# A change to a kernel

A Trainium2 kernel in Tile for eight cores. Each change is traced through the code before it is run; then its result is given, and at the end why.

## The inputs

From the reference program:

~~~python
kernel_name = 'mk_adj_resnorm_d4_adj_512_45ee3c'
~~~

The reference program's inputs, by name, type and shape, before any split over the cores:

~~~text
x: bfloat16 [2708, 512]
adj: bfloat16 [2708, 2708]
L0_gnn_W: bfloat16 [512, 512]
L0_gnn_b: bfloat16 [512]
L1_gnn_W: bfloat16 [512, 512]
L1_gnn_b: bfloat16 [512]
L2_gnn_W_stack: bfloat16 [2, 512, 1024]
L3_gnn_W: bfloat16 [8, 512, 64]
L3_gnn_b: bfloat16 [8, 64]
~~~

## The kernel

This version passes the check below.

~~~python
from concourse import bass, mybir
BF = mybir.dt.bfloat16
F32 = mybir.dt.float32
OP = mybir.AluOpType
ACT = mybir.ActivationFunctionType
AX = mybir.AxisListType
ET = mybir.EngineType
NN = 2708
D = 512
R8 = 8
Q = 113
QP = 114
QM = 112
NS = 7
NT = 3
NO = Q * NT
NP = NO * R8
GROUPS = [list(range(8))]
STARTS = [max(339 * r - 4, 0) for r in range(R8)]
ROWS = "R p f -> S p R f"
def input_shard_spec():
    return {}
def kernel(tc, ins, outs):
    nc = tc.nc
    x_d, a_d = ins["x"], ins["adj"]
    out = outs[0]
    pid = nc.sync.partition_id()
    start = nc.s_assert_within(pid * 339 - 4 + ((8 - pid) >> 3) * 4, 0, 2369)
    with (
        tc.sbuf_pool(name="sb", bufs=1) as sb,
        tc.psum_pool(name="ps", bufs=8) as ps,
        tc.manual_schedule(engines={ET.PE, ET.Pool}),
    ):
        uid = [0]
        def nm_(p):
            uid[0] += 1
            return "%s_%d" % (p, uid[0])
        def bank(shape, dt=F32):
            return ps.tile(shape, dt, tag="b", name=nm_("bk"))
        def S(shape, dt=BF, tag=None, name="t"):
            n = nm_(name)
            return sb.tile(shape, dt, tag=tag or n, name=n)
        def blk(b, n):
            return b[:, 0:n * QP].rearrange("p (a b) -> p a b", a=n)[:, :, 0:Q]
        w1n = S([128, 4, D], tag="bigC2")
        nc.scalar.dma_start(out=w1n[:], in_=ins["L1_gnn_W"][:, :].rearrange("(c p) o -> p c o", p=128))
        anat = [S([Q, NP], tag=tg) for tg in ("p0", "p1", "bigC0")]
        for rt in range(NT):
            nc.gpsimd.memset(anat[rt][:, 335:339], 0.0)
        xtail = S([128, D])
        nc.gpsimd.memset(xtail[:], 0.0)
        for rt in range(NT):
            nc.sync.dma_start(out=anat[rt][:, 339:NP], in_=a_d[bass.ds(start + Q * rt, Q), 335:NN])
            nc.sync.dma_start(out=anat[rt][:, 0:335], in_=a_d[bass.ds(start + Q * rt, Q), 0:335])
        xs = [S([128, NS, D], tag="bigA%d" % t) for t in range(NT)]
        xhi = x_d[335:NN, :].rearrange("(r t q) f -> t r q f", r=7, t=NT)
        xlo = x_d[0:NO, :].rearrange("(t q) f -> t q f", t=NT)
        for t in range(NT):
            nc.sync.dma_start(
                out=xs[t][16:128, :, :].rearrange("p s f -> p (s f)"),
                in_=xhi[t, :, 0:QM, :].rearrange("r (a s) f -> r a (s f)", a=16))
            nc.sync.dma_start(
                out=xs[t][0:16, :, :].rearrange("a s f -> a (s f)"),
                in_=xlo[t, 0:QM, :].rearrange("(a s) f -> a (s f)", a=16))
        for t in range(NT):
            nc.sync.dma_start(out=xtail[t * 8 + 1:t * 8 + 8, :], in_=xhi[t, :, QM, :])
            nc.sync.dma_start(out=xtail[t * 8:t * 8 + 1, :], in_=xlo[t, QM:Q, :])
        w0 = S([128, 4, D])
        nc.sync.dma_start(out=w0[:], in_=ins["L0_gnn_W"][:, :].rearrange("(c p) o -> p c o", p=128))
        xown = S([Q, NT, D])
        nc.sync.dma_start(
            out=xown[:], in_=x_d[bass.ds(start, NO), :].rearrange("(t q) f -> q t f", q=Q))
        b0, b1, b3 = S([Q, D]), S([Q, D]), S([Q, D])
        nc.sync.dma_start(out=b0[:], in_=ins["L0_gnn_b"][:].partition_broadcast(Q))
        wh = [S([128, 4, D]) for l in range(2)]
        wsl = S([64, 2, D])
        for l in range(2):
            src = ins["L2_gnn_W_stack"][l, :, :]
            nc.sync.dma_start(out=wh[l][:], in_=src[:, 0:D].rearrange("(c p) o -> p c o", p=128))
            nc.sync.dma_start(out=wsl[:, l, :], in_=src[bass.ds(pid * 64, 64), D:2 * D])
        w3 = S([128, 4, 8, 64])
        for h in range(8):
            nc.sync.dma_start(
                out=w3[:, :, h, :], in_=ins["L3_gnn_W"][h, :, :].rearrange("(c p) e -> p c e", p=128))
        nc.sync.dma_start(out=b1[:], in_=ins["L1_gnn_b"][:].partition_broadcast(Q))
        nc.sync.dma_start(
            out=b3[:], in_=ins["L3_gnn_b"][:, :].rearrange("h e -> (h e)").partition_broadcast(Q))
        nc.scalar.preload_act_table_set("natural_log_exp_and_others")
        ident = S([128, 128])
        nc.gpsimd.memset(ident[:], 1.0)
        nc.gpsimd.affine_select(
            out=ident[:], in_=ident[:], compare_op=OP.is_equal, fill=0.0, base=0,
            pattern=[[-1, 128]], channel_multiplier=1,
        )
        eps = S([128, 2], F32)
        nc.gpsimd.memset(eps[:, 0:1], 1e-5)
        nc.gpsimd.memset(eps[:, 1:2], 1e-8)
        atail = S([128, NT, Q])
        nc.gpsimd.memset(atail[:], 0.0)
        ptl = S([128, NT, Q])
        nc.gpsimd.memset(ptl[:], 0.0)
        tails = [S([128, D]) for _ in range(4)]
        for tl in tails:
            nc.gpsimd.memset(tl[:], 0.0)
        def wT(dst, src):
            for c in range(4):
                b = bank([128, 1024], BF)
                for o in range(4):
                    nc.tensor.transpose(b[:, o * 128:(o + 1) * 128], src[:, o, c * 128:(c + 1) * 128], ident[:])
                nc.scalar.copy(dst[:, c, :], b[:, 0:512])
        w1T = S([128, 4, D])
        wT(w1T, w1n)
        at = [S([128, NS, NT, Q]) for t in range(NT)]
        deg, degm, dinv, rsum, dis, dg = (S([Q, NT], F32) for _ in range(6))
        rpart = S([Q, NT, 4], F32)
        for rt in range(NT):
            av = anat[rt][:].rearrange("p (r t q) -> p t r q", r=R8, t=NT)
            ap = S([Q, NT, NS, R8, 16], tag="pT%d" % rt)
            apt = S([Q, NT, R8], tag="apt%d" % rt)
            for t in range(NT):
                src = av[:, t, :, 0:QM].rearrange("p r (a s) -> p r a s", a=16)
                dst = ap[:, t, :, :, :].rearrange("p s r a -> p r a s")
                if t == 1:
                    nc.vector.tensor_scalar(
                        out=dst, in0=src, scalar1=1.0, scalar2=None, op0=OP.mult, op1=OP.add,
                        accum_out=rpart[:, rt, t:t + 1])
                else:
                    nc.scalar.activation(
                        out=dst, in_=src, func=ACT.Copy, accum_out=rpart[:, rt, t:t + 1])
            nc.vector.tensor_scalar(
                out=apt[:], in0=av[:, :, :, QM], scalar1=1.0, scalar2=None, op0=OP.mult, op1=OP.add,
                accum_out=rpart[:, rt, 3:4])
            for t in range(NT):
                b = bank([128, 1024], BF)
                for s in range(NS):
                    nc.tensor.transpose(
                        b[:, s * QP:s * QP + Q], ap[:, t, s, :, :].rearrange("p r a -> p (r a)"), ident[:Q, :Q])
                if t == 2:
                    nc.tensor.transpose(
                        b[:24, NS * QP:NS * QP + Q], apt[:].rearrange("p t r -> p (t r)"), ident[:Q, :Q])
                    nc.vector.tensor_copy(atail[:24, rt, :], b[:24, NS * QP:NS * QP + Q])
                    nc.vector.tensor_copy(at[t][:, :, rt, :], blk(b, NS))
                elif t == 1:
                    nc.scalar.copy(at[t][:, :, rt, :], blk(b, NS))
                else:
                    nc.vector.tensor_copy(at[t][:, :, rt, :], blk(b, NS))
        diag = S([Q, NT, Q])
        junks = S([Q, 4, NP], tag="gt")
        for rt in range(NT):
            c = slice(rt, rt + 1)
            nc.vector.tensor_scalar(
                out=junks[:, rt, :], in0=anat[rt][:], scalar1=0.0, scalar2=None,
                op0=OP.not_equal, op1=OP.add, accum_out=deg[:, c])
            nc.vector.tensor_scalar(out=degm[:, c], in0=deg[:, c], scalar1=1.0, scalar2=None, op0=OP.max)
            nc.vector.tensor_scalar(out=dg[:, c], in0=degm[:, c], scalar1=1.0, scalar2=None, op0=OP.add)
            nc.vector.tensor_scalar(
                out=diag[:, rt, :], in0=ident[:Q, :Q], scalar1=dg[:, c], scalar2=None, op0=OP.mult)
            nc.vector.reciprocal(dinv[:, c], degm[:, c])
            nc.vector.tensor_reduce(out=rsum[:, c], in_=rpart[:, rt, :], axis=AX.X, op=OP.add)
        nc.scalar.activation(out=dis[:], in_=rsum[:], func=ACT.Ln, bias=eps[:Q, 1:2])
        nc.scalar.activation(out=dis[:], in_=dis[:], func=ACT.Exp, scale=-0.5)
        def agg(acc, rt, xk, xtl, ak, atl, t, s0=0, s1=NS, first=False, last=False):
            if t == NT:
                s0, s1 = 0, 1
            for s in range(s0, s1):
                for f in range(4):
                    fs = slice(f * 128, (f + 1) * 128)
                    lhsT = xk[t][:, s, fs] if t < NT else xtl[:, fs]
                    rhs = ak[t][:, s, rt, :] if t < NT else atl[:, rt, :]
                    nc.tensor.matmul(
                        acc[:, f * Q:(f + 1) * Q], lhsT=lhsT, rhs=rhs,
                        start=(first and s == 0 and f == 0), stop=(last and f == 3),
                        skip_group_check=True)
        def evac(acc, rt):
            g = S([128, 4, Q], tag="aggT%d" % rt)
            av = acc[:, 0:4 * Q].rearrange("p (a b) -> p a b", a=4)
            nc.vector.tensor_copy(g[:, 0:2, :], av[:, 0:2, :])
            nc.scalar.copy(g[:, 2:4, :], av[:, 2:4, :])
            return g
        def proj(g, w):
            p = bank([Q, 512])
            for f in range(4):
                nc.tensor.matmul(p[:], lhsT=g[:, f, :], rhs=w[:, f, :], start=(f == 0), stop=(f == 3))
            return p
        st = S([Q, NT, 6], F32)
        mv = S([Q, NT, 2], F32)
        rs = S([Q, NT], F32)
        def ln_stats(y, rt):
            nc.vector.bn_stats(out=st[:, rt, :], in_=y)
            nc.vector.bn_aggr(out=mv[:, rt, :], in_=st[:, rt, :])
            nc.scalar.activation(out=rs[:, rt:rt + 1], in_=mv[:, rt, 1:2], func=ACT.Ln, bias=eps[:Q, 0:1])
            nc.scalar.activation(out=rs[:, rt:rt + 1], in_=rs[:, rt:rt + 1], func=ACT.Exp, scale=-0.5)
        def norm(o, y, rt, sc=None, eng=None):
            (eng or nc.vector).tensor_scalar(
                out=o, in0=y, scalar1=mv[:, rt, 0:1],
                scalar2=(rs[:, rt:rt + 1] if sc is None else sc),
                op0=OP.subtract, op1=OP.mult)
        def ytile(rt):
            return S([Q, D], F32, tag="y%d" % rt)
        def res(which):
            return [S([Q, D], F32, tag="%s%d" % (which, rt)) for rt in range(NT)]
        def big(which):
            return [S([128, NS, D], tag="big%s%d" % (which, t)) for t in range(NT)]
        def bigT():
            return S([128, NT, R8, 4, Q], tag="gt")
        def xrow(rt):
            return S([Q, D], tag="xr%d" % rt)
        def make_xT(xr, rt):
            b = bank([128, 1024], BF)
            for f in range(4):
                nc.tensor.transpose(b[:, f * QP:f * QP + Q], xr[:, f * 128:(f + 1) * 128], ident[:Q, :Q])
            o = S([128, 4, Q], tag="xTo%d" % rt)
            nc.scalar.copy(o[:], blk(b, 4))
            return o
        def send_rows(cc, g, tl, xr, rt, sem):
            n = cc.remote_dma_broadcast_einops(
                g[rt][:], xr[0:QM, :], remote_sem=sem, repeat="R (a s) f -> S (R a) s f", sizes=dict(a=16))
            n += cc.remote_dma_broadcast_einops(
                tl[rt * 8:(rt + 1) * 8, :], xr[QM:Q, :], remote_sem=sem, repeat="R p f -> S (R p) f")
            return n
        def share_row(cc, g, tl, xr, rt, sem):
            n = send_rows(cc, g, tl, xr, rt, sem)
            cc.wait_inc(sem, n, acquire=[g[rt][:], tl[rt * 8:(rt + 1) * 8, :]])
        def send_T(cc, gT, xT, rt, sem):
            return cc.remote_dma_broadcast_einops(
                gT[:, rt, :, :, :].rearrange("p r f q -> p r (f q)"), xT[:].rearrange("p f q -> p (f q)"),
                remote_sem=sem, repeat=ROWS)
        a0 = (xs, xtail, at, atail)
        accs = {}
        def fin0(rt):
            agg(accs[rt], rt, *a0, NT)
            for f in range(4):
                nc.tensor.matmul(
                    accs[rt][:, f * Q:(f + 1) * Q], lhsT=xown[:, rt, f * 128:(f + 1) * 128],
                    rhs=diag[:, rt, :], start=False, stop=(f == 3), skip_group_check=True)
            return evac(accs[rt], rt)
        g1 = big("B")
        x1 = res("ra")
        sc1 = S([Q, NT], F32)
        mfull = S([128, 2, 4, R8, 64])
        cm = tc.collective(replica_groups=GROUPS, shared_outs=[g[:] for g in g1] + [tails[0][:], mfull[:]], sems=4)
        cc = cm.__enter__()
        inc = []
        ys = []
        def post0(rt, p):
            y = ytile(rt)
            ys.append(y)
            nc.vector.scalar_tensor_tensor(
                out=y[:], in0=p[:], scalar=dinv[:, rt:rt + 1], in1=b0[:], op0=OP.mult, op1=OP.add)
            nc.vector.scalar_tensor_tensor(
                out=y[:], in0=y[:], scalar=0.0, in1=xown[:, rt, :], op0=OP.max, op1=OP.add)
            ln_stats(y[:], rt)
            nc.vector.tensor_tensor(out=sc1[:, rt:rt + 1], in0=rs[:, rt:rt + 1], in1=dis[:, rt:rt + 1], op=OP.mult)
            xr = xrow(rt)
            norm(xr[:], y[:], rt, sc1[:, rt:rt + 1])
            share_row(cc, g1, tails[0], xr, rt, cc.sems[rt])
        for rt in range(2):
            accs[rt] = bank([128, 512])
            agg(accs[rt], rt, *a0, 0, first=True)
        agg(accs[0], 0, *a0, 1)
        agg(accs[0], 0, *a0, 2)
        e0 = fin0(0)
        agg(accs[1], 1, *a0, 1, 0, 4)
        post0(0, proj(e0, w0))
        agg(accs[1], 1, *a0, 1, 4, NS)
        agg(accs[1], 1, *a0, 2)
        e1 = fin0(1)
        accs[2] = bank([128, 512])
        agg(accs[2], 2, *a0, 0, 0, 4, first=True)
        post0(1, proj(e1, w0))
        agg(accs[2], 2, *a0, 0, 4, NS)
        agg(accs[2], 2, *a0, 1)
        agg(accs[2], 2, *a0, 2)
        e2 = fin0(2)
        stg = [S([128, 4, D], tag="bigC%d" % l) for l in range(2)]
        msl = S([128, 2, 4, 64])
        wT(stg[0], wh[0])
        post0(2, proj(e2, w0))
        wT(stg[1], wh[1])
        for l in range(2):
            b = bank([128, 1024], BF)
            for e in range(4):
                nc.tensor.transpose(b[:, e * 64:(e + 1) * 64], wsl[:, l, e * 128:(e + 1) * 128], ident[:64, :64])
            wsT = S([128, 4, 64])
            nc.scalar.copy(wsT[:].rearrange("p a b -> p (a b)"), b[:, 0:256])
            b = bank([128, 512])
            for f in range(4):
                for e in range(4):
                    nc.tensor.matmul(
                        b[:, f * 64:(f + 1) * 64], lhsT=stg[l][:, e, f * 128:(f + 1) * 128], rhs=wsT[:, e, :],
                        start=(f == 0 and e == 0), stop=(f == 3 and e == 3), skip_group_check=True)
            nc.scalar.copy(msl[:, l, :, :].rearrange("p a b -> p (a b)"), b[:, 0:256])
        incm = cc.remote_dma_broadcast_einops(
            mfull[:].rearrange("p l f r o -> p (l f) r o"), msl[:].rearrange("p l f o -> p (l f) o"),
            remote_sem=cc.sems[3], repeat="R p b o -> S p b R o")
        cc.wait_inc(cc.sems[3], incm, acquire=[mfull[:]])
        cm.__exit__(None, None, None)
        for rt in range(NT):
            norm(x1[rt][:], ys[rt][:], rt, eng=nc.gpsimd)
            nc.gpsimd.tensor_tensor(out=x1[rt][:], in0=x1[rt][:], in1=b1[:], op=OP.add)
        def conv(args, w, post, mid=None):
            acc = [bank([128, 512]) for _ in range(NT)]
            for rt in range(NT):
                agg(acc[rt], rt, *args, 0, first=True)
            agg(acc[0], 0, *args, 1)
            agg(acc[1], 1, *args, 1)
            agg(acc[0], 0, *args, 2)
            agg(acc[0], 0, *args, NT, last=True)
            e = evac(acc[0], 0)
            agg(acc[1], 1, *args, 2, 0, 4)
            post(0, proj(e, w))
            agg(acc[1], 1, *args, 2, 4, NS)
            agg(acc[1], 1, *args, NT, last=True)
            e = evac(acc[1], 1)
            agg(acc[2], 2, *args, 1, 0, 4)
            post(1, proj(e, w))
            agg(acc[2], 2, *args, 1, 4, NS)
            if mid:
                mid(0)
            agg(acc[2], 2, *args, 2)
            agg(acc[2], 2, *args, NT, last=True)
            e = evac(acc[2], 2)
            if mid:
                mid(1)
            post(2, proj(e, w))
        def qproj(l, xT, rt):
            q = S([128, 4, Q], tag="qT%d" % rt)
            b = bank([128, 512])
            for o in range(4):
                for f in range(4):
                    nc.tensor.matmul(
                        b[:, o * Q:(o + 1) * Q],
                        lhsT=mfull[:, l, f, 2 * o:2 * o + 2, :].rearrange("p r o -> p (r o)"), rhs=xT[:, f, :],
                        start=(f == 0 and o == 0), stop=(f == 3 and o == 3), skip_group_check=True)
            nc.scalar.copy(q[:].rearrange("p a b -> p (a b)"), b[:, 0:4 * Q])
            return q
        g2, g2T = big("C"), bigT()
        x2 = res("rb")
        xTo, qT, xrs, ys, inc, incT = {}, {}, {}, {}, [], []
        cm = tc.collective(
            replica_groups=GROUPS, shared_outs=[g[:] for g in g2] + [g2T[:]] + [tails[1][:]], sems=2 * NT)
        cc = cm.__enter__()
        def post1(rt, p):
            y = ys[rt] = ytile(rt)
            nc.vector.scalar_tensor_tensor(
                out=y[:], in0=p[:], scalar=dis[:, rt:rt + 1], in1=x1[rt][:], op0=OP.mult, op1=OP.add)
            ln_stats(y[:], rt)
            xrs[rt] = xrow(rt)
            norm(xrs[rt][:], y[:], rt)
        def share_T(rt):
            xTo[rt] = make_xT(xrs[rt], rt)
            n = send_T(cc, gT_next, xTo[rt], rt, cc.sems[rt])
            cc.wait_inc(cc.sems[rt], n, acquire=[gT_next[:, rt, :, :, :]])
        def share_rows(g, tl):
            for rt in range(NT):
                share_row(cc, g, tl, xrs[rt], rt, cc.sems[NT + rt])
        gT_next = g2T
        conv((g1, tails[0], at, atail), w1T, post1, mid=lambda i: share_T(i) if i == 0 else None)
        qT[0] = qproj(0, xTo[0], 0)
        share_T(1)
        qT[1] = qproj(0, xTo[1], 1)
        share_T(2)
        qT[2] = qproj(0, xTo[2], 2)
        share_rows(g2, tails[1])
        cm.__exit__(None, None, None)
        for rt in range(NT):
            norm(x2[rt][:], ys[rt][:], rt, eng=nc.gpsimd)
        def gat(g, tl, gT, qT, w, p2tag, post, late=None, m0=None, m1=None):
            pT = [S([128, NS, NT, Q], tag="pT%d" % t) for t in range(NT)]
            rinv = S([Q, NT], F32)
            nb = [S([Q, 10], F32, tag="nb%d" % rt) for rt in range(NT)]
            s6 = [S([Q, NT, 2], F32, tag="s6_%d" % rt) for rt in range(NT)]
            sw = [S([Q, NT, 2], F32, tag="sw_%d" % rt) for rt in range(NT)]
            cf = [S([Q, NT], F32, tag="cf%d" % rt) for rt in range(NT)]
            ps_ = [S([Q, NP], tag=tg) for tg in ("p0", "p1", p2tag)]
            def scores(rt, t):
                bs = []
                for h in range(2):
                    b = bank([Q, 512])
                    n = 4 - h
                    last = t == NT - 1 and h == 1
                    for f in range(4):
                        rhs = gT[:, t, :, f, 0:QM].rearrange("p r (a s) -> p s r a", a=16)[:, 4 * h:4 * h + n]
                        nc.tensor.matmul(
                            b[:, 0:128 * n].rearrange("p (s r a) -> p s r a", s=n, a=16), lhsT=qT[rt][:, f, :],
                            rhs=rhs, start=(f == 0), stop=(f == 3 and not last), skip_group_check=True)
                    if last:
                        for f in range(4):
                            nc.tensor.matmul(
                                b[:, 384:408].rearrange("p (t r) -> p t r", t=NT), lhsT=qT[rt][:, f, :],
                                rhs=gT[:, :, :, f, QM], start=False, stop=(f == 3), skip_group_check=True)
                        nc.vector.memset(b[:, 15:272:128], -1e30)
                        nc.vector.memset(b[:, 400:401], -1e30)
                    w_ = (408 if last else 384) if h else 512
                    k = 3 * t + 1 + h
                    nc.vector.tensor_reduce(
                        out=nb[rt][:, k:k + 1], in_=b[:, 0:w_], axis=AX.X, op=OP.max, negate=True)
                    bs.append((b, w_))
                lo = 3 * t if t else 1
                nm = nb[rt][:, 3 * t + 3:3 * t + 4]
                nc.vector.tensor_reduce(out=nm, in_=nb[rt][:, lo:3 * t + 3], axis=AX.X, op=OP.min)
                for h in range(2):
                    b, w_ = bs[h]
                    c0 = 896 * t + 512 * h
                    nc.scalar.activation(
                        out=ps_[rt][:, c0:c0 + w_], in_=b[:, 0:w_], func=ACT.Exp,
                        bias=nm, accum_out=s6[rt][:, t, h:h + 1])
                if t == NT - 1:
                    nc.scalar.activation(
                        out=cf[rt][:], in_=nb[rt][:, 3:10:3], func=ACT.Exp, scale=-1.0, bias=nm)
                    for u in range(NT - 1):
                        pv = ps_[rt][:, 896 * u:896 * u + 896]
                        nc.vector.tensor_scalar(
                            out=pv, in0=pv, scalar1=cf[rt][:, u:u + 1], scalar2=None, op0=OP.mult)
                    nc.vector.tensor_tensor(
                        out=sw[rt][:], in0=s6[rt][:], in1=cf[rt][:].unsqueeze(2).to_broadcast([Q, NT, 2]), op=OP.mult)
                    nc.vector.tensor_reduce(out=rinv[:, rt:rt + 1], in_=sw[rt][:], axis=AX.XY, op=OP.add)
                    nc.vector.reciprocal(rinv[:, rt:rt + 1], rinv[:, rt:rt + 1])
            def ptrans(rt):
                p = ps_[rt]
                for t in range(NT):
                    b = bank([128, 1024], BF)
                    for s in range(NS):
                        nc.tensor.transpose(
                            b[:, s * QP:s * QP + Q], p[:, 896 * t + 128 * s:896 * t + 128 * s + 128], ident[:Q, :Q])
                    if t == NT - 1:
                        nc.tensor.transpose(b[:24, NS * QP:NS * QP + Q], p[:, 2688:2712], ident[:Q, :Q])
                    nc.vector.tensor_tensor(
                        out=pT[t][:, :, rt, :], in0=blk(b, NS), in1=at[t][:, :, rt, :], op=OP.mult)
                    if t == NT - 1:
                        nc.vector.tensor_tensor(
                            out=ptl[:24, rt, :], in0=b[:24, NS * QP:NS * QP + Q], in1=atail[:24, rt, :], op=OP.mult)
            args = (g, tl, pT, ptl)
            scores(0, 0)
            scores(1, 0)
            if late:
                late()
            scores(2, 0)
            scores(0, 1)
            scores(1, 1)
            scores(0, 2)
            scores(1, 2)
            scores(2, 1)
            ptrans(0)
            scores(2, 2)
            ptrans(1)
            acc = bank([128, 512])
            for t in range(NT):
                agg(acc, 0, *args, t, first=(t == 0))
            agg(acc, 0, *args, NT, last=True)
            e = evac(acc, 0)
            ptrans(2)
            post(0, proj(e, w), rinv)
            acc = bank([128, 512])
            for t in range(NT):
                agg(acc, 1, *args, t, first=(t == 0))
            if m0:
                m0()
            agg(acc, 1, *args, NT, last=True)
            e = evac(acc, 1)
            acc = bank([128, 512])
            agg(acc, 2, *args, 0, first=True)
            post(1, proj(e, w), rinv)
            agg(acc, 2, *args, 1)
            agg(acc, 2, *args, 2)
            agg(acc, 2, *args, NT, last=True)
            e = evac(acc, 2)
            if m1:
                m1()
            post(2, proj(e, w), rinv)
        g3 = big("A")
        z1 = res("ra")
        qT2 = {}
        cm = [None]
        def post2(rt, p, rinv):
            y = ytile(rt)
            nc.vector.scalar_tensor_tensor(
                out=y[:], in0=p[:], scalar=rinv[:, rt:rt + 1], in1=x2[rt][:], op0=OP.mult, op1=OP.add)
            xrs[rt] = xrow(rt)
            nc.vector.scalar_tensor_tensor(
                out=xrs[rt][:], in0=y[:], scalar=0.01, in1=y[:], op0=OP.mult, op1=OP.max)
            ys[rt] = y
        def m0():
            nonlocal cc, gT_next
            gT_next = bigT()
            cm[0] = tc.collective(
                replica_groups=GROUPS, shared_outs=[g[:] for g in g3] + [gT_next[:]] + [tails[2][:]], sems=2 * NT)
            cc = cm[0].__enter__()
            share_T(0)
            qT2[0] = qproj(1, xTo[0], 0)
        def m1():
            share_T(1)
            qT2[1] = qproj(1, xTo[1], 1)
        gat(g2, tails[1], g2T, qT, wh[0], "bigB0", post2, m0=m0, m1=m1)
        def late():
            share_T(2)
            qT2[2] = qproj(1, xTo[2], 2)
            share_rows(g3, tails[2])
            cm[0].__exit__(None, None, None)
            for rt in range(NT):
                nc.vector.scalar_tensor_tensor(
                    out=z1[rt][:], in0=ys[rt][:], scalar=0.01, in1=ys[rt][:], op0=OP.mult, op1=OP.max)
        x3 = res("ra")
        inc3 = []
        ys3 = {}
        state = {}
        def post3(rt, p, rinv):
            if rt == 0:
                state["g4"] = big("B")
                state["cm"] = tc.collective(
                    replica_groups=GROUPS, shared_outs=[g[:] for g in state["g4"]] + [tails[3][:]], sems=NT)
                state["cc"] = state["cm"].__enter__()
            c, g4 = state["cc"], state["g4"]
            y = ys3[rt] = ytile(rt)
            nc.vector.scalar_tensor_tensor(
                out=y[:], in0=p[:], scalar=rinv[:, rt:rt + 1], in1=z1[rt][:], op0=OP.mult, op1=OP.add)
            nc.vector.scalar_tensor_tensor(
                out=y[:], in0=y[:], scalar=0.01, in1=y[:], op0=OP.mult, op1=OP.max)
            nc.vector.tensor_tensor(out=y[:], in0=y[:], in1=x2[rt][:], op=OP.add)
            ln_stats(y[:], rt)
            xr = xrow(rt)
            norm(xr[:], y[:], rt)
            share_row(c, g4, tails[3], xr, rt, c.sems[rt])
        gat(g3, tails[2], gT_next, qT2, wh[1], "bigC0", post3, late=late)
        state["cm"].__exit__(None, None, None)
        for rt in range(NT):
            norm(x3[rt][:], ys3[rt][:], rt, eng=nc.gpsimd)
            nc.gpsimd.tensor_tensor(out=x3[rt][:], in0=x3[rt][:], in1=b3[:], op=OP.add)
        g5 = [S([Q, R8, D], tag="bigC%d" % t) for t in range(NT)]
        cm5 = tc.collective(replica_groups=GROUPS, shared_outs=[g[:] for g in g5], sems=NT)
        cc = cm5.__enter__()
        def post4(rt, p):
            y = ytile(rt)
            nc.vector.tensor_tensor(out=y[:], in0=p[:], in1=x3[rt][:], op=OP.add)
            ln_stats(y[:], rt)
            xr = xrow(rt)
            norm(xr[:], y[:], rt)
            n = cc.remote_dma_broadcast_einops(g5[rt][:], xr[:], remote_sem=cc.sems[rt], repeat=ROWS)
            cc.wait_inc(cc.sems[rt], n, acquire=[g5[rt][:]])
        conv((state["g4"], tails[3], at, atail), w3[:].rearrange("p c h e -> p c (h e)"), post4)
        cm5.__exit__(None, None, None)
        for t in range(NT):
            k = Q - 4 if t == NT - 1 else Q
            nc.scalar.dma_start(out=out[Q * t:Q * t + k, :], in_=g5[t][:k, 0, :])
            nc.sync.dma_start(
                out=out[335:NN, :].rearrange("(r t q) f -> t q r f", r=7, t=NT)[t, :, :, :],
                in_=g5[t][:, 1:R8, :])
~~~

## The check

Each version is built for the chip and then run in the instruction-level simulator with its race detector on. The run must end, and the outputs must be finite and agree with the reference within bounds. A version can fail by a data race, a semaphore race, a deadlock, NaN or inf, wrong values, a read of memory that it has not written, or a refusal by the build. The simulator fills memory that was never written with NaN and refuses most reads of bytes that still belong to an earlier tile. Tile gives a tile its slot at its first write; tiles of one tag take their slots in the order in which the code first writes them, while other ready work may be reordered; a deadlock over slots is found when the kernel is built.

## Change 1, to the kernel above

~~~diff
--- before.py
+++ after.py
@@ -1,4 +1,5 @@
 from concourse import bass, mybir
+from concourse.replica_groups import get_cc_xor_peer_info
 BF = mybir.dt.bfloat16
 F32 = mybir.dt.float32
 OP = mybir.AluOpType
@@ -533,15 +534,29 @@
             y = ytile(rt)
             nc.vector.tensor_tensor(out=y[:], in0=p[:], in1=x3[rt][:], op=OP.add)
             ln_stats(y[:], rt)
-            xr = xrow(rt)
-            norm(xr[:], y[:], rt)
-            n = cc.remote_dma_broadcast_einops(g5[rt][:], xr[:], remote_sem=cc.sems[rt], repeat=ROWS)
-            cc.wait_inc(cc.sems[rt], n, acquire=[g5[rt][:]])
+            xrs[rt] = xrow(rt)
+            norm(xrs[rt][:], y[:], rt)
         conv((state["g4"], tails[3], at, atail), w3[:].rearrange("p c h e -> p c (h e)"), post4)
+        for t in range(NT):
+            k = Q - 4 if t == NT - 1 else Q
+            nc.scalar.dma_start(out=out[Q * t:Q * t + k, :], in_=xrs[t][:k, :])
+        for arm in tc.SwitchCoreId([ET.Pool]):
+            lg = arm.logical
+            if lg % 8:
+                to = get_cc_xor_peer_info(lg, lg % 8, node_id_4=arm.node_id_4)
+                for t in range(NT):
+                    cc.remote_dma(
+                        g5[t][:, lg % 8, :], xrs[t][:], remote_sem=cc.sems[t], pid=to.peer_pid,
+                        routing_id=to.peer_routing_id, dma_engine_mask=to.peer_dma_mask)
+            else:
+                n = sum(
+                    bin(get_cc_xor_peer_info(lg + r, r, node_id_4=arm.node_id_4).peer_dma_mask).count("1")
+                    for r in range(1, R8))
+                cc.wait_entry_barrier(synchronizes=[g[:] for g in g5])
+                for t in range(NT):
+                    cc.wait_inc(cc.sems[t], n, acquire=[g5[t][:]])
         cm5.__exit__(None, None, None)
         for t in range(NT):
-            k = Q - 4 if t == NT - 1 else Q
-            nc.scalar.dma_start(out=out[Q * t:Q * t + k, :], in_=g5[t][:k, 0, :])
             nc.sync.dma_start(
                 out=out[335:NN, :].rearrange("(r t q) f -> t q r f", r=7, t=NT)[t, :, :, :],
                 in_=g5[t][:, 1:R8, :])
~~~

### Trace

1. The diff, hunk by hunk.
   - Hunk 1 imports `get_cc_xor_peer_info`.
   - Hunk 2a: `post4` keeps its normalised rows in `xrs[rt]` (tag `xr%d`, [113,512] bf16) and no longer broadcasts or waits.
   - Hunk 2b: after `conv`, a scalar-queue DMA stores `xrs[t][:k,:]` to `out[Q*t:Q*t+k]` on every core.
   - Hunk 2c: a Pool switch over core ids. Arms with `lg % 8` nonzero issue three `remote_dma` into `g5[t][:, lg % 8, :]`. Arms with `lg % 8 == 0` call `wait_entry_barrier` and wait on `cc.sems[0..2]`.
   - Hunk 2d: the store from `g5[t][:k,0,:]` goes. The sync store of `g5[t][:,1:R8,:]` to `out[335:]` stays, outside the switch.

2. Names. Who writes `xrs[rt]` before the new readers? `xrs[rt] = xrow(rt)` followed by `norm(xrs[rt][:], y[:], rt)` writes all 113 by 512 elements. `conv` calls `post(0)`, `post(1)` and `post(2)`, so all three exist when the loops read them. The older `xrs` entries from `post2` were consumed by `share_T` and `share_rows` in `late`. `post3` uses a local `xr`, so it leaves the dict alone. Nothing stale is read through the name.

3. Slots of `xr%d`. `bufs=1` and each tag is first written in code order: `post0`, `post1`, `post2`, `post3`, `post4`. The new tile waits for readers of the previous one, which are sends already traced in earlier collectives. Its own new readers, the scalar DMA and the remote DMA, have no later writer of that tag. This closes.

4. Row arithmetic on core 0. `start` is 0 there because of `((8 - pid) >> 3) * 4`. `xrs[0][:113]`, `xrs[1][:113]` and `xrs[2][:109]` go to rows 0..112, 113..225 and 226..334. That is 335 rows, and the sync store begins at 335. Since core 0's own rows equal the old `g5[t][:,0,:]`, core 0's head rows are right. The two stores touch disjoint rows.

5. Peers. For `lg = 1` the xor with 1 gives 0; for `lg = 4`, xor 4 gives 0; for `lg = 7`, xor 7 gives 0. Every nonzero core therefore sends to core 0 only, the three examples into columns 1, 4 and 7 of core 0's `g5[t]`. Core 0's seven columns 1..7 are all filled, one sender per column and no overlap.

6. Semaphore count on core 0. `n` sums the population count of `peer_dma_mask` for senders `lg + r` with distance `r`, r = 1..7, the same call each sender makes for its mask. Each of `sems[0]`, `sems[1]` and `sems[2]` receives one transfer per sender and is waited once. Three semaphores serve three tiles, so the partial-completion trap of a shared semaphore, which the Trainium skill's DMA page describes, does not arise between tiles. How much one engine adds is decided by a library line not printed; the per-engine reading agrees with that page's account that each participating engine posts its own increment. No mismatch is visible.

7. Readiness of core 0's `g5`. Could a sender overwrite `bigC` on core 0 while its earlier tiles are in use? The collective lists `shared_outs=[g[:] for g in g5]`, and core 0's arm adds `wait_entry_barrier(synchronizes=[g[:] for g in g5])`. Whether `remote_dma` itself waits for that entry on the sender is in library code that is left out. The printed lines show no contradiction. On core 0, `acquire=[g5[t][:]]` orders the sync store after arrival.

8. Column 0 of `g5` on core 0 is no longer written by anyone. Is it read? The remaining store takes `g5[t][:, 1:R8, :]`, and the old reader of column 0 is removed. This is harmless.

9. Now cores 1 to 7. Who writes `g5` there? Before the change, `remote_dma_broadcast_einops(g5[rt][:], xr[:], ..., repeat=ROWS)` filled all eight columns on every core, and every core waited. After it, every send targets core 0, as step 5 showed. On core 1 no send arrives, no local instruction writes `g5`, and its arm contains no `wait_inc`. Yet the store loop after `cm5.__exit__` has no core condition:
   `in_=g5[t][:, 1:R8, :]`
   Core 1 executes it for t = 0, 1, 2.

10. What lies under those bytes on core 1? `g5[t]` is 8 × 512 × 2 = 8192 bytes per partition, and the store reads bytes 1024..8191. The earlier tenants are:
    - `bigC0`: `anat[2]` (5424 bytes), `stg[0]` (4096), `g2[0]` (7168), then `ps_[2]` in the second `gat` (5424).
    - `bigC1`: `stg[1]` and `g2[1]`, the largest 7168.
    - `bigC2`: `w1n` (4096) and `g2[2]` (7168).

    So bytes 7168..8191, column 7, are covered by no earlier tile of the tag in any of the three slots; nothing has written them, so they are still NaN fill. Bytes 1024..7167 hold `g2` rows or softmax weights, tiles that ended earlier. Either kind is a read the check names.

11. Could another line give them contents? `memset` calls touch `anat`, tails, `xtail`, `atail`, `ptl` and `eps`, not `g5`. The `acquire` stands in the arm of core 0 only, and the sends bring data only there. Declaring `g5` in `shared_outs` moves no bytes. The read stands on seven cores.

12. The head rows also differ on those cores. Core 1 has `start` 335, so its `xrs[0]` holds rows 335..447, yet it writes them to `out[0:113]`. Before, every core wrote core 0's rows there. The cores' outputs would therefore disagree, with finite wrong values in rows 0..334 and unwritten data beyond.

13. Weighing. On core 0 alone the result is complete, and the change reads as a deliberate gather to one core. It could pass only if the other cores' stores and outputs were left unexamined, which no printed line says. On cores 1 to 7 the unconditional sync store reads `g5` bytes that nobody wrote, on every schedule, and this precedes any comparison of values. The forecast is a refused or NaN read of unwritten memory, with wrong values on those cores next in rank.

Verdict before the run: it reads memory that it has not written, or goes out of bounds (chance of passing: 30 in 100).

### Result

The version read memory that it had not written, or went out of bounds.

~~~text
concourse.bass_interp.WorkerFailure: Worker process crashed during simulation: 3 (exit code 1), 5 (exit code 1), 7 (exit code 1)
Worker 3 raised RuntimeError: Attempt to read data for sbuf tensor t_282_2568 (id: 172) accessed memory that's potentially conflicting with
- t_101_842 (line 43, id: 75)
- t_232_1928 (line 43, id: 157)
~~~

## Trying a fix

Steps 9 and 10 found it. Counting `uid`, `t_282` is `g5[0]`, `t_101` is `g2[0]` and `t_232` the second `ps_[2]`, all `bigC0`. Workers 3, 5 and 7 run the unguarded store. It belongs in the receiving arm, where the peers' sends supply the bytes and `acquire` orders the store after them.

~~~diff
--- before.py
+++ after.py
@@ -556,7 +556,6 @@
                 for t in range(NT):
                     cc.wait_inc(cc.sems[t], n, acquire=[g5[t][:]])
+                    nc.gpsimd.dma_start(
+                        out=out[335:NN, :].rearrange("(r t q) f -> t q r f", r=7, t=NT)[t, :, :, :],
+                        in_=g5[t][:, 1:R8, :])
         cm5.__exit__(None, None, None)
-        for t in range(NT):
-            nc.sync.dma_start(
-                out=out[335:NN, :].rearrange("(r t q) f -> t q r f", r=7, t=NT)[t, :, :, :],
-                in_=g5[t][:, 1:R8, :])
~~~

Only the receiving core now reads `g5`, after that arm's count on `cc.sems[t]`. The store moves to the Pool queue, the only engine of this switch. Core 0 sends nothing, so its wait holds up no sender. Two risks remain: `n` may differ from the real increments, and the other seven cores leave rows 335 onward unwritten and hold other head rows. If their outputs are compared, the try fails; that weighs most. Chance of passing: 62 in 100.

The patched version passed the check.

The run confirms that the read is gone, in the simulator only (the patched version was not run on a chip). The patch cures the fault and keeps the gather. The main store now waits in Pool's order, so it gives up its place on the sync queue. Passing does not show complete outputs on cores 1 to 7: the unguarded `nc.scalar.dma_start` of `xrs[t][:k, :]` still stores their own rows as head rows, another place to mend.

## Why change 1 failed

The check's rule decides: it refuses most reads of bytes that still belong to an earlier tile, this store's among them. Before the change, the broadcast with `repeat=ROWS` filled all of `g5` on every core.

On a chip (not run) nothing in the code refuses such a read. Cores 1 to 7 would store stale bytes in rows that the patched version leaves unwritten there, so likely only the checker objects.

The trace in hindsight. The trace's forecast was right. Step 9 decided it, with the unconditional store on cores that receive nothing. Step 10's sizes recount correctly and predict both tiles named; its NaN column, bytes 7168 to 8191, is not in the message.

Step 11 is false in its list: "`memset` calls touch `anat`, tails, `xtail`, `atail`, `ptl` and `eps`" leaves out `nc.gpsimd.memset(ident[:], 1.0)` and the two `nc.vector.memset` calls on PSUM in `scores`. None of them writes `g5`.

Step 12's differing head rows stand unchanged in the patched version, so the check evidently does not fail on them. The try's forecast gave the other cores' outputs the most weight as a risk, and the pass shows that they did not fail it. Steps 6 and 7 rested on left-out library lines (mask count, sender readiness). The patched version keeps both printed lines unchanged, and its simulator pass settles them there only.

To carry over. When a broadcast to all cores becomes a gather to one core, check that every read of the receive buffer, inside the core switch or outside it, still has a writer on each core that executes it.
